# A change to a kernel

A Trainium2 kernel in raw Bass. Each change is traced through the code before it is run; then its result is given, and at the end why.

## The inputs

The reference program's inputs, by name, type and shape:

~~~text
x: float32 [64, 128, 256]
ctx_768: float32 [64, 128, 192]
L0_xattn_w_q: float32 [256, 1024]
L0_xattn_w_k: float32 [192, 1024]
L0_xattn_w_v: float32 [192, 1024]
L0_xattn_w_o: float32 [1024, 256]
L0_xattn_b_o: float32 [256]
L0_ffn_gate: float32 [256, 8]
L0_ffn_W1: float32 [8, 256, 512]
L0_ffn_b1: float32 [8, 512]
L0_ffn_W2: float32 [8, 512, 256]
L0_ffn_b2: float32 [8, 256]
~~~

## The kernel

This version passes the check below. Parts that the changes do not touch are left out, as marked.

~~~python
from contextlib import ExitStack
import numpy as np
import concourse.bass as bass
from concourse import mybir
F32, F32R, I32, BF16 = mybir.dt.float32, mybir.dt.float32r, mybir.dt.int32, mybir.dt.bfloat16
ALU = mybir.AluOpType
ACT = mybir.ActivationFunctionType
AX = mybir.AxisListType
P = 128
HEAD = 64
EPS_LN = 1e-5
GUARD = 1e-12
TOP = 2
BIG = float(1 << 17)
EARLIER, PREV, CUR, NEXT = "earlier", "prev", "cur", "next"
class Signal:
    def __init__(self, sem, events, pairs):
        self.sem, self.events, self.pairs = sem, events, pairs
    def present(self, it):
        last = {EARLIER: self.pairs + 1, PREV: self.pairs, CUR: self.pairs - 1, NEXT: self.pairs - 2}
        first = {EARLIER: 2, PREV: 1, CUR: 0, NEXT: -1}
        return [name for name, of in self.events if first[of] <= it <= last[of]]
    def before(self, it):
        return sum(len(self.present(j)) for j in range(-1, it))
# ... lines 25 to 30 left out
def wait(engine, signal, it, name, back=0):
    value = signal.at(it, name)
    if isinstance(value, int):
        value -= back
        if value > 0:
            engine.wait_ge(signal.sem, value)
    else:
        engine.wait_ge(signal.sem, value - back)
def program(nc, x, ctx, w_q, w_k, w_v, w_o, b_o, gate, W1, b1, W2, b2, out):
    tokens, D = x.shape
    C = ctx.shape[1]
    INNER = w_q.shape[1]
    HEADS = INNER // HEAD
    E, _, H = W1.shape
    PAIRS = tokens // (2 * P)
    HALF = HEADS // 2
    CHUNKS = INNER // P
    SCALE = HEAD ** -0.5
    DC = D // P
# ... lines 50 to 68 stand in the diff
    assert len(A_EVENTS) % A_BANKS == 0
    HI_EVENTS = [e for e in A_EVENTS if e[0][0] in "tqk"]
    UNITS = [(f"u{n}", CUR) for n in range(8)]
    LATE = [("u6", PREV), ("u7", PREV)] + [(f"u{n}", CUR) for n in range(6)]
    NEAR = [("u7", PREV)] + [(f"u{n}", CUR) for n in range(7)]
    LAST = [("u5", PREV), ("u6", PREV), ("u7", PREV)] + [(f"u{n}", CUR) for n in range(5)]
    ex = ExitStack()
    with ex:
        def sem(name):
            return ex.enter_context(nc.semaphore(name))
        def signal(name, events):
            return Signal(sem(name), events, PAIRS)
        psum = [ex.enter_context(nc.psum_tensor(f"bank_{n}", [P, 512], F32))
                for n in ("a0", "a1", "a2", "s0", "s1", "t0", "t1", "v")]
        bank_a, bank_s, bank_t, bank_v = psum[0:3], psum[3:5], psum[5:7], psum[7]
        def sb_in(stack):
            return lambda name, shape, dt=F32: stack.enter_context(nc.sbuf_tensor(name, shape, dt))
        keep = sb_in(ex)
        ident = keep("ident", [P, P])
        before = keep("before", [P, E, E])
        run = keep("run", [P, E])
        region0 = keep("region0", [P, E])
        RAWS = 5
        UNIT = 1024
        STEPS = 4
# ... lines 94 to 105 left out
        with ExitStack() as a:
# ... lines 107 to 123 left out
            xres = sb("xres", [P, 2, D])
# ... lines 125 to 133 left out
            rows = sb("rows", [P, 2, ROW])
# ... lines 135 to 143 left out
            g_neg, g_log, g_exp = small("g_neg"), small("g_log", E), small("g_exp", E)
# ... lines 145 to 150 left out
            slot = sb("slot", [P, 2, 2], I32)
            def wide(t, n):
                return t.rearrange("p (m o) -> p m o", o=1).to_broadcast([P, t.shape[1], n])
            w_hi, w_lo = sem("w_hi"), sem("w_lo")
            zeroed = sem("zeroed")
            x_in, c_in, r_in, x1_out = sem("x_in"), sem("c_in"), sem("r_in"), sem("x1_out")
            sent = sem("sent")
            a_full, a_done = signal("a_full", A_EVENTS), signal("a_done", A_EVENTS)
            a_hi = signal("a_hi", HI_EVENTS)
            s_full, s_low, s_exp = signal("s_full", UNITS), signal("s_low", UNITS), signal("s_exp", UNITS)
# ... lines 161 to 176 stand in the diff
                WEIGHTS.append(([w[P:C, :], w[P:C, :]], d2[:, :], None))
            for c in range(0, CHUNKS, 4):
                WEIGHTS.append(([w_o[c * P:(c + 4) * P, :].rearrange("(c p) d -> p c d", p=P)],
# ... lines 180 to 186 stand in the diff
            stage_more = sb("stage_more", [P, NW - RAWS, 1024])
            def raw_of(n, like=None):
                raw = stage[:, n * UNIT:(n + 1) * UNIT] if n < RAWS else stage_more[:, n - RAWS, :]
# ... lines 190 to 199 left out
            def has(it, of):
                first, last = {EARLIER: (2, PAIRS + 1), PREV: (1, PAIRS), CUR: (0, PAIRS - 1), NEXT: (-1, PAIRS - 2)}[of]
                return not isinstance(it, int) or first <= it <= last
# ... lines 203 to 225 left out
                def body(it):
                    if has(it, NEXT) and not (isinstance(it, int) and it < 0):
                        wait(sp, ln1_step, it - 1, "ln1")
                        wait(sp, a_full, it - 1, "q00")
                        load_x(it)
                    if has(it, PREV):
                        wait(sp, a_done, it, "o1")
                        dst = out[bass.ds((it - 1) * (2 * P), 2 * P), :].rearrange("(b p) d -> p b d", p=P)
                        sp.dma_start(dst, x1[:, :, :]).then_inc(x1_out, 16)
                    if has(it, CUR):
                        src = x[bass.ds(it * (2 * P), 2 * P), :].rearrange("(b p) d -> p b d", p=P)
                        sp.dma_start(xres[:, :, :], src).then_inc(r_in, 16)
# ... lines 238 to 250 left out
            def _(pool):
# ... lines 252 to 263 left out
                pool.iota(expert_no[:, :], [[1, E]], base=0, channel_multiplier=0,
                          allow_small_or_imprecise_dtypes=True).then_inc(made, 1)
                pool.iota(pad[:, :, D], [[P, 2]], base=tokens, channel_multiplier=1,
                          allow_small_or_imprecise_dtypes=True).then_inc(made, 1)
                pool.iota(run[:, :], [[REGION, E]], base=0, channel_multiplier=0,
                          allow_small_or_imprecise_dtypes=True).then_inc(made, 1)
                pool.iota(region0[:, :], [[REGION, E]], base=0, channel_multiplier=0,
                          allow_small_or_imprecise_dtypes=True).then_inc(made, 1)
                pool.wait_ge(made, 15)
                pool.affine_select(out=ident[:, :], in_=ident[:, :], compare_op=ALU.not_equal, fill=1.0,
                                   base=0, pattern=[[-1, P]], channel_multiplier=1).then_inc(made, 1)
                pool.affine_select(out=upper[:, :], in_=upper[:, :], compare_op=ALU.is_ge, fill=1.0,
                                   base=0, pattern=[[-1, P]], channel_multiplier=1).then_inc(made, 1)
                pool.affine_select(out=before[:, :, :], in_=before[:, :, :], compare_op=ALU.is_ge, fill=1.0,
                                   base=0, pattern=[[-1, E], [1, E]], channel_multiplier=0).then_inc(made, 1)
                pool.wait_ge(made, 18)
                def rstd_of(it, k):
                    if k == 0:
                        wait(pool, ln1_step, it, "agg1")
                    else:
                        wait(pool, dve_step, it, "agg2")
                    pool.tensor_tensor(shifted[:, k, :], mean_var[:, k, :, 1], eps[:, :],
                                       ALU.add).then_inc(pool_step.sem, 1)
                    wait(pool, pool_step, it, f"shift{k + 1}")
                    pool.tensor_tensor(rstd[:, k, :], shifted[:, k, :], mhalf[:, :],
                                       ALU.pow).then_inc(pool_step.sem, 1)
                def norm(it, n):
                    wait(pool, s_inv, it + 1 if n == 7 else it, f"u{n}")
                    pool.tensor_tensor(prob[:, n % 4, :, :], prob[:, n % 4, :, :], wide(inv[:, n % 4, :], P),
# ... lines 293 to 321 stand in the diff
                                           bo[:, :].rearrange("p (o d) -> p o d", o=1).to_broadcast([P, 2, D]),
                                           ALU.add).then_inc(pool_step.sem, 1)
                def zero_keys():
                    wait(pool, pool_step, -1, "rstd1")
# ... lines 326 to 330 left out
                pool.dma_start(lists[E * REGION:E * REGION + TILE, :].rearrange("(b p) d -> p b d", p=P),
                               pad[:, :, :]).then_inc(sent, 16)
                iterations(pool, body)
                pool.wait_ge(sent, 64 * PAIRS + 16)
            @block.scalar
            def _(act):
# ... lines 337 to 369 left out
                def hi_out(it, name, n):
                    wait(act, v_full, it, name)
                    c = 4 * (n // 4) + 2 * (n % 2)
                    act.activation(ot[0][:, (n % 4) // 2, c:c + 2, :],
                                   bank_v[:, 0:2 * P].rearrange("p (c q) -> p c q", c=2), ACT.Copy).then_inc(v_hi.sem, 1)
                def body(it):
                    for n in range(8):
                        if isinstance(it, int) and (it, n) in WHEN:
                            prepare(*WHEN[it, n])
                        late, of = LATE[n]
                        if has(it, of):
                            copy_t(it, late, (n - 2) % 8)
                        if has(it, CUR):
                            exps(it, n)
                        for name, o in A_SLOTS[n]:
                            if (name, o) in HI_EVENTS and has(it, o):
# ... lines 386 to 392 stand in the diff
                            last.then_inc(g_exps.sem, 1)
                iterations(act, body)
            @block.vector
            def _(dve):
                def prepare(first, last):
                    for n in range(first, last):
# ... lines 399 to 404 left out
                        dve.tensor_tensor(lo, raw, hi.bitcast(F32), ALU.subtract).then_inc(w_lo, 1)
                done, routes = dve_step.sem, route_step.sem
                steps = (ln1_step.sem, dve_step.sem)
                def after_step(it, name):
                    wait(dve, dve_step, it, name)
# ... lines 410 to 416 left out
                def second_part(it, name):
# ... lines 418 to 458 left out
                def low_out(it, name, n):
                    wait(dve, v_hi, it - 1 if n == 5 else it, name)
                    c = 4 * (n // 4) + 2 * (n % 2)
                    dve.tensor_tensor(ot[1][:, (n % 4) // 2, c:c + 2, :],
                                      bank_v[:, 0:2 * P].rearrange("p (c q) -> p c q", c=2),
                                      ot[0][:, (n % 4) // 2, c:c + 2, :].bitcast(F32),
                                      ALU.subtract).then_inc(v_lo.sem, 1)
# ... lines 466 to 468 left out
                def aggregate(k):
                    for b in range(2):
                        last = dve.bn_aggr(mean_var[:, k, b, :], stats[:, k, b, :])
                    last.then_inc(steps[k], 1)
                def normalise(it, k, src, dst):
                    wait(dve, pool_step, it, f"rstd{k + 1}")
                    for b in range(2):
                        last = dve.tensor_scalar(dst[b], src[:, b, :], mean_var[:, k, b, 0:1], rstd[:, k, b:b + 1],
                                                 ALU.subtract, ALU.mult)
                    last.then_inc(steps[k], 1)
                def gate_scores(it):
# ... lines 480 to 486 stand in the diff
                    last.then_inc(routes, 1)
                    wait(dve, route_step, it, "g_best")
                    dve.scalar_tensor_tensor(g_sum[:, :], g_best[:, :, 0], GUARD, g_best[:, :, 1],
                                             ALU.max, ALU.add).then_inc(routes, 1)
                    for b in range(2):
                        last = dve.max_index(g_where[:, b, :], g_best[:, b, :], g_exp[:, b, :])
                    last.then_inc(routes, 1)
                    wait(dve, route_step, it, "g_sum")
                    dve.reciprocal(g_inv[:, :], g_sum[:, :]).then_inc(routes, 1)
                    wait(dve, route_step, it, "g_where")
                    for b in range(2):
                        each = expert_no[:, :].rearrange("p (o e) -> p o e", o=1).to_broadcast([P, TOP, E])
                        last = dve.tensor_tensor(g_one[:, b, :, :], each, wide(g_where[:, b, 0:TOP], E), ALU.is_equal)
                    last.then_inc(routes, 1)
                    wait(dve, route_step, it, "g_one")
                    dve.tensor_tensor(g_mask[:, :, :], g_one[:, :, 0, :], g_one[:, :, 1, :], ALU.add).then_inc(routes, 1)
                def gate_weights(it):
                    wait(dve, route_step, it, "g_mask")
                    dve.tensor_tensor(g_sel[:, :, :], g_mask[:, :, :], g_exp[:, :, :], ALU.mult).then_inc(routes, 1)
                    wait(dve, route_step, it, "g_sel")
                    dve.tensor_tensor(rows[:, :, D + 1:ROW], g_sel[:, :, :], wide(g_inv[:, :], E),
                                      ALU.mult).then_inc(routes, 1)
                def slots_of(it):
                    wait(dve, a_done, it, "f0")
                    for b in range(2):
                        place = p_pos[:, b, :].rearrange("p (o e) -> p o e", o=1).to_broadcast([P, TOP, E])
                        last = dve.tensor_tensor(p_one[:, b, :, :], g_one[:, b, :, :], place, ALU.mult)
                    last.then_inc(routes, 1)
                    wait(dve, route_step, it, "p_one")
                    dve.tensor_reduce(p_slot[:, :, :], p_one[:, :, :, :], AX.X, ALU.add).then_inc(routes, 1)
                    wait(dve, route_step, it, "p_slot")
                    dve.tensor_copy(slot[:, :, :], p_slot[:, :, :]).then_inc(routes, 1)
                def body(it):
# ... lines 520 to 568 stand in the diff
                def three(dst, stat, move, start, stop):
                    for m, (s, r) in enumerate(((0, 1), (1, 0), (0, 0))):
# ... lines 571 to 576 left out
                        last = pe.transpose(bank_t[n % 2][:, h * P:(h + 1) * P], prob[:, n % 4, h, :], ident[:, :])
                    last.then_inc(t_full.sem, 1)
# ... lines 579 to 585 stand in the diff
                        last = three(bank_s[n % 2][:, k * 2 * P:(k + 1) * 2 * P],
                                     [qt[s][:, g, c, b * P:(b + 1) * P] for s in range(2)],
                                     [kt[s][:, g, b, c, :, :].rearrange("p s k -> p (s k)") for s in range(2)], True, True)
                    last.then_inc(s_full.sem, 1)
# ... lines 590 to 598 stand in the diff
                    before_it = LAST[(n + 2) % 8][0]
# ... lines 600 to 607 left out
                def product(it, name):
                    dst = a_bank(it, name)
                    kind, k = name[0], int(name[-1])
                    wait(pe, a_done, it, name, A_BANKS)
                    if kind == "t":
                        wait(pe, ln1_step, it, "ln1")
# ... lines 614 to 650 left out
                    elif kind == "y":
                        wait(pe, dve_step, it, "ln2")
# ... lines 653 to 659 stand in the diff
                                                 start=c == 0, stop=c == DC - 1)
# ... lines 661 to 670 left out
                def body(it):
                    for n in range(8):
# ... lines 673 to 681 stand in the diff
                            pe.wait_ge(const, 32)
                        late, of = LATE[n]
                        if has(it, of):
                            transposes(it, late, (n - 2) % 8)
                        if has(it, CUR):
# ... lines 687 to 692 stand in the diff
                pe.wait_ge(made, 18)
                iterations(pe, body)
# ... lines 695 to 701 stand in the diff
            b1t = sb("b1t", [P, E * HC])
            b2_all = sb("b2_all", [P, E * D])
            one = lambda name, *shape, dt=F32: sb(name, [1, *shape], dt)
            count = one("count", E)
# ... lines 706 to 710 left out
            expert_f, offset_f, row_f, row_c = (one("expert_f", TILES), one("offset_f", TILES),
                                                one("row_f", TILES), one("row_c", TILES))
# ... lines 713 to 718 stand in the diff
                names = "abc"[:len(shape)]
# ... lines 720 to 722 left out
            ysum = in_stage(UNIT + STEPS * 2 * ROW, STEPS, 2, D)
# ... lines 724 to 730 left out
            bank_x, bank_h, bank_y = psum[0:2], [psum[2:4], psum[4:6]], psum[6:8]
# ... lines 732 to 740 left out
            def wait_split(engine, n):
                who, count = splitter(n)
                engine.wait_ge(stage_lo[who], count)
            stage_hi, stage_lo = sem("stage_hi"), {"dve": sem("stage_lo_dve"), "pool": sem("stage_lo_pool")}
            bias_in, bias_full, bias_done = sem("bias_in"), sem("bias_full"), sem("bias_done")
            table, numbered, padded = sem("table"), sem("numbered"), sem("padded")
            x_tile = [sem(f"x_tile{n}") for n in range(STEPS)]
# ... lines 748 to 762 stand in the diff
                sp.dma_start(b1_rows[:, :], b1.rearrange("e (c p) -> (e c) p", p=P)).then_inc(bias_in, 16)
                sp.dma_start(b2_all[:, :], b2.rearrange("e d -> (e d)").rearrange("(o n) -> o n", o=1)
                             .to_broadcast([P, E * D])).then_inc(bias_in, 16)
                sp.wait_ge(table, 1)
                for e in range(E):
                    end = sp.value_load(end_of[0:1, e:e + 1], min_val=e * REGION, max_val=e * REGION + tokens)
# ... lines 769 to 780 stand in the diff
                        row = sp.value_load(row_of[0:1, bass.ds(j, 1)], min_val=0, max_val=E * REGION)
                        sp.dma_start(xs[:, u, :, :], lists[bass.ds(row, TILE), :].rearrange("(b p) d -> p b d", p=P)
                                     ).then_inc(x_tile[u], 16)
                tiles(sp, body)
            @block.gpsimd
# ... lines 786 to 818 stand in the diff
                    act.wait_ge(stage_in[n % RAWS], 16 * (n // RAWS + 1))
                    act.activation(part_of(n, 0), staged(n, parts), ACT.Copy).then_inc(stage_hi, 1)
                    m = n + RAWS - 2
                    if RAWS <= m < len(STAGED):
                        wait_split(act, n - 2)
                        act.dma_start(staged(m, STAGED[m][2]), STAGED[m][0]).then_inc(stage_in[m % RAWS], 16)
                def x_part(j, u):
                    act.wait_ge(x_full, j + 1)
                    act.activation(xst[0][:, u % 2, :, :], bank_x[u % 2][:, :].rearrange("p (c t) -> p c t", c=DC),
                                   ACT.Copy).then_inc(x_hi, 1)
                def set_weights(j, u):
                    e = act.value_load(weights_of[0:1, bass.ds(j, 1)], min_val=0, max_val=(E - 1) * SPAN)
# ... lines 831 to 836 stand in the diff
                    act.activation(hidt[0][:, u % 2, at, :], hid[:, at, :], ACT.Copy).then_inc(h_hi, 1)
# ... lines 838 to 856 stand in the diff
                    for n in range(first, last):
# ... lines 858 to 863 left out
                def next_step(instruction):
                    instruction.then_inc(table, 1)
                    dve.wait_ge(table, next(t))
                dve.tensor_copy(end_of[:, :], run[0:1, :]).then_inc(table, 1)
# ... lines 868 to 872 left out
                next_step(dve.tensor_tensor(ahead_m[:, :, :], before[0:1, :, :],
                                            tiles_f[:, :].rearrange("p (o f) -> p o f", o=1).to_broadcast([1, E, E]),
                                            ALU.mult))
# ... lines 876 to 882 stand in the diff
                next_step(dve.tensor_reduce(expert_f[:, :], past[:, :, :], AX.X, ALU.add))
                next_step(dve.tensor_scalar(expert_of[:, :], expert_f[:, :], float(E - 1), None, ALU.min))
                next_step(dve.tensor_scalar(weights_of[:, :], expert_f[:, :], float(E - 1), float(SPAN),
                                            ALU.min, ALU.mult))
                next_step(dve.tensor_tensor(past[:, :, :], past[:, :, :], per_tile(jump[:, :]), ALU.mult))
                next_step(dve.tensor_reduce(offset_f[:, :], past[:, :, :], AX.X, ALU.add))
# ... lines 889 to 895 stand in the diff
                def x_part(j, u):
                    dve.wait_ge(x_hi, j + 1)
# ... lines 898 to 904 stand in the diff
                    dve.tensor_copy(number[:, u, :], xs[:, u, :, D]).then_inc(tagged, 1)
# ... lines 906 to 913 left out
                def h_part(j, u, half):
                    dve.wait_ge(h_hi, 2 * j + 1 + half)
                    at = slice(half * HC // 2, (half + 1) * HC // 2)
                    dve.tensor_tensor(hidt[1][:, u % 2, at, :], hid[:, at, :], hidt[0][:, u % 2, at, :].bitcast(F32),
# ... lines 918 to 948 stand in the diff
                    for m, (s, r) in enumerate(((0, 1), (1, 0), (0, 0))):
                        last = pe.matmul(dst, stat[s], move[r], start=start and m == 0, stop=stop and m == 2)
                    return last
                def turn_x(j, u):
                    if isinstance(j, int):
                        pe.wait_ge(x_tile[u], 16 * (j // STEPS + 1))
                    else:
                        pe.wait_ge(x_tile[u], (j - u) * (16 // STEPS) + 16)
# ... lines 957 to 973 left out
                def down(j, u, e):
                    pe.wait_ge(h_lo, 2 * (j + 1))
                    for b in range(2):
                        for c in range(HC):
                            last = three(bank_y[u % 2][:, b * D:(b + 1) * D],
# ... lines 979 to 999 stand in the diff
def kernel(x, ctx_768, L0_xattn_w_q, L0_xattn_w_k, L0_xattn_w_v, L0_xattn_w_o, L0_xattn_b_o, L0_ffn_gate,
# ... lines 1001 to 1004 left out
    B, S, D = x.shape
# ... lines 1006 to 1017 left out
~~~

## The check

Each version is built for the chip and then run in the instruction-level simulator with its race detector on. The run must end, and the outputs must be finite and agree with the reference within bounds. A version can fail by a data race, a semaphore race, a deadlock, NaN or inf, wrong values, a read of memory that it has not written, or a refusal by the build. The simulator fills memory that was never written with NaN and refuses most reads of bytes that still belong to an earlier tile.

## Change 1, to the kernel above

~~~diff
--- before.py
+++ after.py
@@ -50,19 +50,19 @@
     HC = H // P
     TILE = 2 * P
     REGION = tokens + TILE
-    TILES = TOP * tokens // TILE + E
+    TILES = (TOP * tokens + E * (TILE - 1)) // TILE
     ROW = D + 1 + E
-    assert C == P + HEAD and D == 2 * P and HEADS == 16 and TILES % 2 == 0 and PAIRS >= 4
+    assert C == P + HEAD and D == 2 * P and HEADS == 16 and PAIRS >= 4
     lists = nc.dram_tensor("lists", ((E + 1) * REGION, ROW), F32, kind="Internal").ap()
     A_SLOTS = [
-        [("v00", CUR), ("o0", PREV)],
-        [("q10", CUR), ("k10", CUR), ("f0", EARLIER), ("f1", EARLIER)],
-        [("v01", CUR), ("o1", PREV)],
-        [("q11", CUR), ("k11", CUR), ("v10", CUR)],
-        [("v11", CUR), ("t0", NEXT), ("t1", NEXT)],
-        [("y0", PREV), ("y1", PREV), ("q00", NEXT)],
-        [("k00", NEXT), ("q01", NEXT), ("l0", PREV)],
-        [("k01", NEXT)],
+        [("q10", CUR), ("k10", CUR), ("l0", EARLIER)],
+        [("o0", PREV)],
+        [("k11", CUR), ("q11", CUR)],
+        [("f0", EARLIER), ("f1", EARLIER), ("v10", CUR), ("v11", CUR), ("t0", NEXT), ("t1", NEXT)],
+        [("o1", PREV)],
+        [("q00", NEXT), ("k00", NEXT)],
+        [("q01", NEXT), ("v00", NEXT)],
+        [("y0", PREV), ("y1", PREV), ("k01", NEXT), ("v01", NEXT)],
     ]
     A_EVENTS = [e for slot in A_SLOTS for e in slot]
     A_BANKS = 3
@@ -161,16 +161,14 @@
             s_inv, s_norm = signal("s_inv", NEAR), signal("s_norm", UNITS)
             t_full, t_copy = signal("t_full", LATE), signal("t_copy", LATE)
             v_full, v_hi, v_lo = signal("v_full", LATE), signal("v_hi", LATE), signal("v_lo", LAST)
-            dve_step = signal("dve_step", [(s, PREV) for s in (
-                "bn2_0", "bn2_1", "agg2", "ln2", "g_neg")])
+            dve_step = signal("dve_step", [("g_neg", EARLIER)] + [(s, PREV) for s in ("bn2_0", "bn2_1", "agg2", "ln2")])
             route_step = signal("route_step", [(s, EARLIER) for s in (
                 "g_best", "g_sum", "g_where", "g_inv", "g_one", "g_mask", "g_sel", "g_w", "p_one", "p_slot", "slot")])
             ln1_step = signal("ln1_step", [("bn1_0", NEXT), ("bn1_1", NEXT), ("agg1", NEXT), ("ln1", NEXT)])
             pool_step = signal("pool_step", [
-                ("ids", EARLIER),
-                ("shift1", NEXT), ("rstd1", NEXT), ("shift2", PREV), ("rstd2", PREV), ("xres", CUR)])
+                ("shift1", NEXT), ("rstd1", NEXT), ("ids", EARLIER), ("shift2", PREV), ("rstd2", PREV), ("xres", CUR)])
             routed = signal("routed", [("routed", EARLIER)])
-            g_exps = signal("g_exps", [("g_exp", PREV)])
+            g_exps = signal("g_exps", [("g_exp", EARLIER)])
             WEIGHTS = [([w_q[c * P:(c + 1) * P, :]], wq[0][:, c, :], wq[1][:, c, :]) for c in range(DC)]
             for w, d, d2 in ((w_k, wk, wk2), (w_v, wv, wv2)):
                 WEIGHTS.append(([w[0:P, :]], d[0][:, :], d[1][:, :]))
@@ -180,7 +178,7 @@
                                 wo[0][:, c:c + 4, :], wo[1][:, c:c + 4, :]))
             NW = len(WEIGHTS)
             Q_READY, K_READY, V_READY = DC, DC + 2, DC + 4
-            WHEN = {(-1, 4): (0, Q_READY), (-1, 5): (Q_READY, K_READY), (-1, 7): (K_READY, V_READY),
+            WHEN = {(-1, 4): (0, Q_READY), (-1, 5): (Q_READY, K_READY), (-1, 6): (K_READY, V_READY),
                     (0, 4): (V_READY, NW)}
             assert INNER == 4 * D == 1024
             w_raw = [sem(f"w_raw{n}") for n in range(NW)]
@@ -293,29 +291,29 @@
                                        ALU.mult).then_inc(s_norm.sem, 1)
                 def body(it):
                     for n in range(8):
-                        if n == 2 and has(it, NEXT):
+                        if n == 1 and has(it, NEXT):
                             rstd_of(it, 0)
                             if isinstance(it, int) and it == -1:
                                 zero_keys()
                                 pool.wait_ge(const, 32)
-                        if n == 3 and has(it, PREV):
-                            rstd_of(it, 1)
-                        if n == 1 and has(it, EARLIER):
+                        if n == 3 and has(it, EARLIER):
                             pool.wait_ge(sent, (it - 2) * 64 + 16)
                             pool.tensor_tensor(rows[:, :, D], rows[:, :, D], step_id[:, :],
                                                ALU.add).then_inc(pool_step.sem, 1)
-                        if has(it, CUR):
-                            norm(it, n)
-                        if n == 2 and has(it, EARLIER):
+                        if n == 5 and has(it, PREV):
+                            rstd_of(it, 1)
+                        if n == 4 and has(it, EARLIER):
                             wait(pool, route_step, it, "slot")
                             wait(pool, pool_step, it, "ids")
                             pool.tensor_tensor(spare[:, 1:2], spare[:, 0:1], spare[:, 0:1],
                                                ALU.mult).then_inc(routed.sem, 1)
-                        if n in (2, 3) and has(it, EARLIER):
+                        if n in (4, 5) and has(it, EARLIER):
                             for k in range(TOP):
                                 pool.indirect_dma_start(
-                                    lists, bass.IndirectOffsetOnAxis(ap=slot[:, n - 2, k:k + 1], axis=0),
-                                    rows[:, n - 2, :], None).then_inc(sent, 16)
+                                    lists, bass.IndirectOffsetOnAxis(ap=slot[:, n - 4, k:k + 1], axis=0),
+                                    rows[:, n - 4, :], None).then_inc(sent, 16)
+                        if has(it, CUR):
+                            norm(it, n)
                     if has(it, CUR):
                         pool.wait_ge(r_in, (it + 1) * 16)
                         pool.tensor_tensor(xres[:, :, :], xres[:, :, :],
@@ -386,7 +384,7 @@
                                 hi_part(it, name)
                         if has(it, of):
                             hi_out(it, late, (n - 2) % 8)
-                        if n == 7 and has(it, PREV):
+                        if n == 1 and has(it, EARLIER):
                             wait(act, dve_step, it, "g_neg")
                             for b in range(2):
                                 last = act.activation(g_exp[:, b, :], g_log[:, b, :], ACT.Exp, bias=g_neg[:, b:b + 1])
@@ -480,7 +478,7 @@
                     wait(dve, a_done, it, "l0")
                     dve.tensor_reduce(g_neg[:, :], g_log[:, :, :], AX.X, ALU.max, negate=True).then_inc(done, 1)
                 def gate_top(it):
-                    wait(dve, g_exps, it - 1, "g_exp")
+                    wait(dve, g_exps, it, "g_exp")
                     dve.tensor_copy(g_turn[:, :], g_exp[:, :, 0])
                     for b in range(2):
                         last = dve.max(g_best[:, b, :], g_exp[:, b, :])
@@ -520,49 +518,43 @@
                     for n in range(8):
                         if isinstance(it, int) and (it, n) in WHEN:
                             prepare(*WHEN[it, n])
-                        name, of = LAST[n]
-                        if has(it, of) and n in (0, 2):
-                            low_out(it, name, (n - 3) % 8)
                         if has(it, CUR):
                             lowest(it, n)
-                        name, of = LAST[n]
-                        if has(it, of) and n not in (0, 2):
-                            low_out(it, name, (n - 3) % 8)
-                        if n == 2 and has(it, NEXT):
+                        if n == 1 and has(it, NEXT):
                             wait(dve, ln1_step, it, "bn1_1")
-                        if n == 3 and has(it, PREV):
+                        if n == 5 and has(it, PREV):
                             after_step(it, "bn2_1")
                         name, of = NEAR[n]
                         if has(it, of):
                             inverse(it, name, (n - 1) % 8)
-                        if n == 2 and has(it, NEXT):
+                        if n == 1 and has(it, NEXT):
                             aggregate(0)
-                        if n == 3 and has(it, PREV):
+                        if n == 5 and has(it, PREV):
                             aggregate(1)
-                        if n == 1 and has(it, PREV):
-                            second_part(it, "o0")
-                        if n == 7 and has(it, PREV):
-                            second_part(it, "l0")
+                        name, of = LAST[n]
+                        if has(it, of):
+                            low_out(it, name, (n - 3) % 8)
+                        if n == 1 and has(it, EARLIER):
+                            gate_top(it)
+                            gate_weights(it)
+                        for name, of in A_SLOTS[n]:
+                            if has(it, of):
+                                second_part(it, name)
+                        if n == 0 and has(it, EARLIER):
                             gate_scores(it)
-                        if n == 1 and has(it, NEXT):
+                        if n == 0 and has(it, NEXT):
                             dve.wait_ge(x_in, (it + 2) * 16)
                             statistics(0, xin)
-                        if n == 3 and has(it, NEXT):
+                        if n == 2 and has(it, NEXT):
                             normalise(it, 0, xin, [xn[:, 0, :], xn[:, 1, :]])
-                        for name, of in A_SLOTS[n]:
-                            if has(it, of) and name not in ("o0", "l0"):
-                                second_part(it, name)
-                        if n == 2 and has(it, PREV):
+                        if n == 3 and has(it, EARLIER):
+                            slots_of(it)
+                        if n == 4 and has(it, PREV):
                             wait(dve, a_done, it, "o1")
                             statistics(1, x1)
-                        if n == 4 and has(it, PREV):
+                        if n == 6 and has(it, PREV):
                             dve.wait_ge(sent, (it - 1) * 64 + 16)
                             normalise(it, 1, x1, [rows[:, b, 0:D] for b in range(2)])
-                        if n == 0 and has(it, EARLIER):
-                            gate_top(it)
-                            gate_weights(it)
-                        if n == 1 and has(it, EARLIER):
-                            slots_of(it)
                 iterations(dve, body)
             @block.tensor
             def _(pe):
@@ -579,7 +571,7 @@
                 def scores(it, n):
                     g, b = n // 4, (n % 4) // 2
                     if n % 4 < 2:
-                        wait(pe, a_done, it if g else it - 1, f"k{g}{n % 4}")
+                        wait(pe, a_done, it if g else it - 1, "q11" if n == 5 else f"k{g}{n % 4}")
                     wait(pe, s_exp, it, f"u{n}", 2)
                     for k in range(2):
                         c = 2 * (n % 2) + k
@@ -590,9 +582,9 @@
                 def values(it, name, n):
                     g, b = n // 4, (n % 4) // 2
                     if g == 0:
-                        wait(pe, a_done, it, f"v0{b}")
+                        wait(pe, a_done, it - 1, f"v0{b}")
                     elif n < 6:
-                        wait(pe, a_done, it, "v10")
+                        wait(pe, a_done, it, f"v1{b}")
                     else:
                         wait(pe, a_done, it - 1, "v11")
                     wait(pe, t_copy, it, name)
@@ -653,7 +645,7 @@
                         for c in range(DC):
                             last = pe.transpose(dst[:, c * P:(c + 1) * P], rows[:, k, c * P:(c + 1) * P], ident[:, :])
                     elif kind == "l":
-                        wait(pe, a_done, it, "y1")
+                        wait(pe, a_done, it - 1, "y1")
                         for b in range(2):
                             for c in range(DC):
                                 last = pe.matmul(dst[:, b * E:(b + 1) * E], yt[:, b, c, :], gate_sb[:, c, :],
@@ -673,9 +665,8 @@
                         if isinstance(it, int) and it == -1 and n == 5:
                             pe.wait_ge(w_lo, Q_READY)
                         if isinstance(it, int) and it == -1 and n == 6:
-                            pe.wait_ge(w_lo, K_READY)
+                            pe.wait_ge(w_lo, V_READY)
                         if isinstance(it, int) and it == 0 and n == 0:
-                            pe.wait_ge(w_lo, V_READY)
                             pe.wait_ge(zeroed, 4)
                         if isinstance(it, int) and it == 1 and n == 0:
                             pe.wait_ge(w_lo, NW)
@@ -687,6 +678,8 @@
                             scores(it, n)
                         for name, o in A_SLOTS[n]:
                             if has(it, o):
+                                if isinstance(it, int) and it == -1 and name == "k00":
+                                    pe.wait_ge(w_lo, K_READY)
                                 product(it, name)
                         if has(it, of):
                             values(it, late, (n - 2) % 8)
@@ -695,7 +688,8 @@
         with ExitStack() as stack:
             sb = sb_in(stack)
             SPAN = DC * H
-            assert TILES % STEPS == 0 and SPAN == HC * D == 1024 and RAWS == 5 and E * HC <= P
+            FULL = (TILES - 1) // STEPS * STEPS
+            assert 1 < TILES - FULL <= STEPS and SPAN == HC * D == 1024 and RAWS == 5 and E * HC <= P
             w1 = [sb(f"w1_{s}", [P, E * SPAN], F32R) for s in "hl"]
             w2 = [sb(f"w2_{s}", [P, E * SPAN], F32R) for s in "hl"]
             b1_rows = sb("b1_rows", [E * HC, P])
@@ -713,6 +707,8 @@
             expert_of = one("expert_of", TILES, dt=I32)
             weights_of = one("weights_of", TILES, dt=I32)
             row_of = one("row_of", TILES, dt=I32)
+            opens, laps, need_of = one("opens", TILES), one("laps", TILES), one("need_of", TILES, dt=I32)
+            half_no = one("half_no", 1 + (TILES + 1) // 2 * 2)
             end_of = one("end_of", E, dt=I32)
             def in_stage(first, *shape):
                 view = stage[:, first:first + int(np.prod(shape))]
@@ -748,15 +744,21 @@
             x_full, x_hi, x_lo, tagged = sem("x_full"), sem("x_hi"), sem("x_lo"), sem("tagged")
             w_set, turned = sem("w_set"), sem("turned")
             h_full, h_relu, h_hi, h_lo = sem("h_full"), sem("h_relu"), sem("h_hi"), sem("h_lo")
-            y_full, y_biased, y_weighted, added = sem("y_full"), sem("y_biased"), sem("y_weighted"), sem("added")
+            y_full, y_scaled, y_ready = sem("y_full"), sem("y_scaled"), sem("y_ready")
+            added = [sem(f"added{k}") for k in range(2)]
             def due(engine, s, value):
                 if not isinstance(value, int) or value > 0:
                     engine.wait_ge(s, value)
+            def landed_from(engine, j, u):
+                if not isinstance(j, int) or j >= STEPS:
+                    engine.wait_ge(added[u % 2], (j - u) * 16 + (u // 2 + 1 - STEPS // 2) * 32)
             def tiles(engine, body):
-                body(0, False)
-                with engine.Fori(1, TILES // STEPS - 1) as it:
-                    body(it * STEPS, False)
-                body(TILES - STEPS, True)
+                body(0, STEPS)
+                with engine.Fori(1, FULL // STEPS) as it:
+                    body(it * STEPS, STEPS)
+                body(FULL, TILES - FULL)
+            def present(j):
+                return not isinstance(j, int) or j < TILES
             block = stack.enter_context(nc.Block())
             @block.sync
             def _(sp):
@@ -769,12 +771,12 @@
                     sp.dma_start(lists[bass.ds(end, TILE), :].rearrange("(b p) d -> p b d", p=P),
                                  pad[:, :, :]).then_inc(padded, 16)
                 sp.wait_ge(padded, 16 * E)
-                sp.wait_ge(table, 18)
+                sp.wait_ge(table, 21)
                 for n in range(len(STAGED)):
                     if n + RAWS >= len(STAGED) and n % RAWS in (1, 2, 3):
                         wait_split(sp, n)
-                def body(j0, last):
-                    for u in range(STEPS):
+                def body(j0, count):
+                    for u in range(count):
                         j = j0 + u
                         due(sp, x_full, j + 1 - STEPS)
                         due(sp, tagged, j + 1 - STEPS)
@@ -786,33 +788,33 @@
             def _(pool):
                 pool.iota(tile_no[:, :], [[1, TILES]], base=0, channel_multiplier=0,
                           allow_small_or_imprecise_dtypes=True).then_inc(numbered, 1)
+                pool.iota(half_no[:, 1:], [[1, (TILES + 1) // 2], [0, 2]], base=0, channel_multiplier=0,
+                          allow_small_or_imprecise_dtypes=True).then_inc(numbered, 1)
                 pool.memset(turn[:, :], 0.0).then_inc(turned, 1)
                 for n in range(len(STAGED)):
                     if splitter(n)[0] == "pool":
                         pool.wait_ge(stage_hi, n + 1)
                         pool.tensor_tensor(part_of(n, 1), staged(n, STAGED[n][2]), part_of(n, 0).bitcast(F32),
                                            ALU.subtract).then_inc(stage_lo["pool"], 1)
-                def weigh(j, u):
-                    pool.wait_ge(y_biased, j + 1)
-                    for b in range(2):
-                        pool.tensor_tensor(ysum[:, u, b, :], ysum[:, u, b, :],
-                                           tag[:, u, b:b + 1].to_broadcast([P, D]), ALU.mult).then_inc(y_weighted, 1)
                 def add(j, u):
+                    if not isinstance(j, int) or j > 1:
+                        pool.wait_ge(added[u % 2], (j - u) * 16 + u // 2 * 32)
+                    if not isinstance(j, int) or j > 0:
+                        landed = pool.value_load(need_of[0:1, bass.ds(j, 1)], min_val=32, max_val=16 * TILES)
+                        pool.wait_ge(added[(u + 1) % 2], landed)
                     pool.wait_ge(turned, j + 1)
-                    pool.wait_ge(y_weighted, 2 * (j + 1))
-                    due(pool, added, j * 32)
+                    pool.wait_ge(y_ready, j + 1)
                     pool.tensor_tensor(turn[:, 1:2], turn[:, 0:1], turn[:, 0:1], ALU.mult).then_inc(turned, 1)
                     for b in range(2):
                         pool.indirect_dma_start(out, bass.IndirectOffsetOnAxis(ap=number[:, u, b:b + 1], axis=0),
-                                                ysum[:, u, b, :], None, compute_op=ALU.add).then_inc(added, 16)
-                def body(j0, last):
-                    for u in range(STEPS):
-                        weigh(j0 + u, u)
-                        if u > 0 or not isinstance(j0, int) or j0 > 0:
-                            add(j0 + u - 1, (u - 1) % STEPS)
+                                                ysum[:, u, b, :], None, compute_op=ALU.add).then_inc(added[u % 2], 16)
+                def body(j0, count):
+                    for u in range(count):
+                        add(j0 + u, u)
+                pool.wait_ge(table, 21)
                 tiles(pool, body)
-                add(TILES - 1, STEPS - 1)
-                pool.wait_ge(added, 32 * TILES)
+                for k in range(2):
+                    pool.wait_ge(added[k], (TILES + 1 - k) // 2 * 32)
             @block.scalar
             def _(act):
                 for n, (_, _, parts) in enumerate(STAGED):
@@ -831,6 +833,14 @@
                     for s in range(2):
                         act.activation(wst[s][u % 2], w1[s][:, bass.ds(e, SPAN)].bitcast(F32), ACT.Copy)
                     act.activation(bst[:, u % 2, :], b1t[:, bass.ds(e // (SPAN // HC), HC)], ACT.Copy).then_inc(w_set, 1)
+                def weigh(j, u):
+                    act.wait_ge(tagged, j + 1)
+                    act.wait_ge(y_full, j + 1)
+                    landed_from(act, j, u)
+                    for b in range(2):
+                        last = act.activation(ysum[:, u, b, :], bank_y[u % 2][:, b * D:(b + 1) * D], ACT.Copy,
+                                              scale=tag[:, u, b:b + 1])
+                    last.then_inc(y_scaled, 1)
                 def h_part(j, u, half):
                     act.wait_ge(h_relu, 2 * j + 1 + half)
                     at = slice(half * HC // 2, (half + 1) * HC // 2)
@@ -838,19 +848,22 @@
                 for n in range(len(STAGED) - RAWS, len(STAGED)):
                     wait_split(act, n)
                 act.wait_ge(bias_done, 1)
-                act.wait_ge(table, 18)
-                def body(j0, last):
+                act.wait_ge(table, 21)
+                def body(j0, count):
                     if isinstance(j0, int) and j0 == 0:
                         for u in range(2):
                             x_part(u, u)
                             set_weights(u, u)
-                    for u in range(STEPS):
+                    for u in range(count):
                         h_part(j0 + u, u, 0)
                         h_part(j0 + u, u, 1)
-                        if not last or u < STEPS - 2:
+                        if u > 0 or not isinstance(j0, int) or j0 > 0:
+                            weigh(j0 + u - 1, (u - 1) % STEPS)
+                        if present(j0 + u + 2):
                             x_part(j0 + u + 2, u)
                             set_weights(j0 + u + 2, u)
                 tiles(act, body)
+                weigh(TILES - 1, (TILES - 1) % STEPS)
             @block.vector
             def _(dve):
                 def split(first, last):
@@ -876,7 +889,7 @@
                 next_step(dve.tensor_reduce(ahead[:, :], ahead_m[:, :, :], AX.X, ALU.add))
                 next_step(dve.tensor_tensor(upto[:, :], ahead[:, :], tiles_f[:, :], ALU.add))
                 next_step(dve.tensor_scalar(jump[:, :], tiles_f[:, :], -float(TILE), float(REGION), ALU.mult, ALU.add))
-                dve.wait_ge(numbered, 1)
+                dve.wait_ge(numbered, 2)
                 per_tile = lambda v: v.rearrange("p (o e) -> p o e", o=1).to_broadcast([1, TILES, E])
                 next_step(dve.tensor_tensor(past[:, :, :], tile_no[:, :].rearrange("p (j o) -> p j o", o=1)
                                             .to_broadcast([1, TILES, E]), per_tile(upto[:, :]), ALU.is_ge))
@@ -889,7 +902,10 @@
                 next_step(dve.scalar_tensor_tensor(row_f[:, :], tile_no[:, :], float(TILE), offset_f[:, :],
                                                    ALU.mult, ALU.add))
                 next_step(dve.tensor_scalar(row_c[:, :], row_f[:, :], float(E * REGION), None, ALU.min))
-                dve.tensor_copy(row_of[:, :], row_c[:, :]).then_inc(table, 1)
+                next_step(dve.tensor_copy(row_of[:, :], row_c[:, :]))
+                next_step(dve.tensor_tensor(opens[:, 1:TILES], expert_f[:, 1:TILES], expert_of[:, 0:TILES - 1], ALU.is_gt))
+                next_step(dve.tensor_tensor(laps[:, 1:TILES], opens[:, 1:TILES], half_no[:, 1:TILES], ALU.add))
+                dve.tensor_scalar(need_of[:, 1:TILES], laps[:, 1:TILES], 1.0, 32.0, ALU.max, ALU.mult).then_inc(table, 1)
                 split(RAWS, len(STAGED))
                 dve.wait_ge(bias_full, 1)
                 dve.tensor_copy(b1t[:, :], bank_y[0][:, 0:E * HC]).then_inc(bias_done, 1)
@@ -898,7 +914,7 @@
                     dve.tensor_tensor(xst[1][:, u % 2, :, :], bank_x[u % 2][:, :].rearrange("p (c t) -> p c t", c=DC),
                                       xst[0][:, u % 2, :, :].bitcast(F32), ALU.subtract).then_inc(x_lo, 1)
                 def tags(j, u):
-                    due(dve, added, (j + 1 - STEPS) * 32)
+                    landed_from(dve, j, u)
                     dve.wait_ge(x_full, j + 1)
                     e = dve.value_load(expert_of[0:1, bass.ds(j, 1)], min_val=0, max_val=E - 1)
                     dve.tensor_copy(tag[:, u, :], xs[:, u, :, bass.ds(e + (D + 1), 1)].rearrange("p b o -> p (b o)"))
@@ -918,31 +934,30 @@
                                       ALU.subtract).then_inc(h_lo, 1)
                 def bias2(j, u):
                     e = dve.value_load(expert_of[0:1, bass.ds(j, 1)], min_val=0, max_val=E - 1)
-                    dve.wait_ge(y_full, j + 1)
-                    due(dve, added, (j + 1 - STEPS) * 32)
+                    dve.wait_ge(y_scaled, j + 1)
                     for b in range(2):
-                        last = dve.tensor_tensor(ysum[:, u, b, :], bank_y[u % 2][:, b * D:(b + 1) * D],
-                                                 b2_all[:, bass.ds(e * D, D)], ALU.add)
-                    last.then_inc(y_biased, 1)
+                        last = dve.scalar_tensor_tensor(ysum[:, u, b, :], b2_all[:, bass.ds(e * D, D)],
+                                                        tag[:, u, b:b + 1], ysum[:, u, b, :], ALU.mult, ALU.add)
+                    last.then_inc(y_ready, 1)
                 dve.wait_ge(bias_in, 32)
                 for n in range(len(STAGED) - 3, len(STAGED)):
                     wait_split(dve, n)
-                def body(j0, last):
+                def body(j0, count):
                     if isinstance(j0, int) and j0 == 0:
                         x_part(0, 0)
                         x_part(1, 1)
-                    for u in range(STEPS):
+                    for u in range(count):
                         relu(j0 + u, u, 0)
                         relu(j0 + u, u, 1)
                         h_part(j0 + u, u, 0)
                         h_part(j0 + u, u, 1)
-                        if not last or u < STEPS - 2:
+                        if present(j0 + u + 2):
                             x_part(j0 + u + 2, u)
                         tags(j0 + u, u)
                         if u > 0 or not isinstance(j0, int) or j0 > 0:
                             bias2(j0 + u - 1, (u - 1) % STEPS)
                 tiles(dve, body)
-                bias2(TILES - 1, STEPS - 1)
+                bias2(TILES - 1, (TILES - 1) % STEPS)
             @block.tensor
             def _(pe):
                 def three(dst, stat, move, start, stop):
@@ -979,21 +994,21 @@
                                          [hidt[s][:, u % 2, c, b * P:(b + 1) * P] for s in range(2)],
                                          [w2[s][:, bass.ds(e + c * D, D)] for s in range(2)], c == 0, c == HC - 1)
                     last.then_inc(y_full, 1)
-                def body(j0, last):
+                def body(j0, count):
                     if isinstance(j0, int) and j0 == 0:
                         turn_x(0, 0)
                         turn_x(1, 1)
                         up(0, 0)
-                    for u in range(STEPS):
+                    for u in range(count):
                         e = place(j0 + u)
-                        if not last or u < STEPS - 2:
+                        if present(j0 + u + 2):
                             turn_x(j0 + u + 2, (u + 2) % STEPS)
-                        if not last or u < STEPS - 1:
+                        if present(j0 + u + 1):
                             up(j0 + u + 1, (u + 1) % STEPS)
                         down(j0 + u, u, e)
                 pe.wait_ge(bias_in, 32)
                 pe.transpose(bank_y[0][:, 0:E * HC], b1_rows[:, :], ident[0:E * HC, 0:E * HC]).then_inc(bias_full, 1)
-                pe.wait_ge(table, 18)
+                pe.wait_ge(table, 21)
                 for n in range(len(STAGED) - 3, len(STAGED)):
                     wait_split(pe, n)
                 tiles(pe, body)
~~~

### Trace

1. Hunks in order.
 - `TILES` becomes `(TOP*tokens + E*255)//256`. `A_SLOTS` is reordered; l0 becomes EARLIER, v00 and v01 become NEXT.
 - `dve_step`, `pool_step` and `g_exps` event lists change. V weights are prepared at (-1, 6).
 - Pool: rstd, ids and scatter move to other slots; `norm` comes after them. ACT: `g_exp` moves to n == 1 EARLIER. DVE: the body is reordered.
 - PE: waits in `scores`, `values`, "l" and the weight waits change.
 - Second block: `FULL`, `opens`, `laps`, `need_of`, `half_no`; `added` is split into two semaphores; the table count is 21; `weigh` moves to ACT; `bias2` becomes a fused DVE op; the tail body has fewer tiles.

2. A events. New slot sizes 3+1+2+6+1+2+2+4 = 21, old 2+4+2+3+3+3+3+1 = 21, and 21 % 3 = 0. Iteration -1 now has 8 events (t0 t1 q00 k00 q01 v00 k01 v01), iteration 0 has 14. `a_bank` is not printed. Iteration 0 of the old version also had 14, so the mapping already had to follow a count that is no multiple of 3.

3. Do `scores` waits still cover both operands? u0 waits k00 of it-1, after q00. u1 waits k01, after q01. u4 waits k10, after q10. Slot 2 is now k11, q11, and u5 waits "q11", the later one.

4. Overwrites of q and k. q10 in slot 0 replaces what u4 and u6 of the last pair read. ACT runs `exps(it, 0)` and DVE `lowest(it, 0)` first; both follow PE's u0 scores, and matmuls complete in order. k00 NEXT in slot 5 replaces what u0 and u2 read, which is past.

5. V tiles. v00 NEXT is written in slot 6, read by u0 and u1 (PE n=2, 3). v01 in slot 7 is read by u2 and u3 (n=4, 5). v10 and v11 in slot 3 were last read by u4 to u7 PREV, ending at n=1. DVE's `low_out` of u0 precedes slot 3's second parts, and that of u3 precedes slot 6's. The read side: `wait(pe, a_done, it - 1, f"v0{b}")` and `f"v1{b}"` name the writing iteration.

6. Transposed inputs. t0 and t1 follow q11, k11, v10 and v11 on PE, so `a_full` of t0 implies those reads ended. xn is written at DVE n=2 and read at PE n=3 behind "ln1".

7. `ot`. o0 reads it at PE n=1; `hi_out` of u0 overwrites at n=2 behind `v_full` u0. o1 runs in slot 4, and `values` of u2 follows it in the same PE slot, so `hi_out` of u2 follows o1.

8. Gate path. y0 and y1 of pair p are in iteration p+1, l0 in p+2, and the wait is y1 of it-1. DVE: l0, `gate_scores` (g_neg), then at n=4 to 6 bn2_0, bn2_1, agg2, ln2, matching `dve_step`. Pool order: shift1, rstd1 (n=1), ids (n=3), shift2, rstd2 (n=5), xres. That matches too.

9. Is there a cycle at n=1? `gate_top` waits for ACT's exp, after `hi_out` of u7, which needs `values` of u7, which needs the bank released by `low_out` of u6. DVE issues `low_out` before `gate_top`, and o0 needs only slot 0 results plus u5. No cycle.

10. A cycle through Pool? `norm(3)` needs DVE's n=4 inverse, so the "slot" wait at Pool n=4 asks for DVE n=3, already past. `norm(4)` needs DVE's n=5 inverse, then agg2 follows with no Pool need. DVE n=6 waits rstd2 and `sent`; Pool issues both before `norm(5)`. At it=2 the wait is 80 = 16 + 64, exactly the pad plus pair 0. The rows are then free.

11. Startup. At -1, PE n=5 waits Q_READY, k00 waits K_READY, n=6 waits V_READY. DVE reaches `prepare` at n=6 after k00, which needs only K_READY from its n=5. This clears.

12. Tiles. The most tiles needed is floor((2·tokens + 255E)/256), the new value. With the old count a multiple of 4, TILES % 4 = 3. Taking 39 as an example: FULL = 36, bodies at 0, 4..32 and 36 with 3 tiles. `present(38)` is true at u=0 and false after. The final `weigh` and `bias2` use u=2.

13. `need_of`. half_no[j] = (j-1)//2. Opposite-parity tiles before j number (j+1)//2 = half_no + 1, demanded when the expert changes. Otherwise j-1 may be in flight; within one expert a token occurs once, so rows are distinct. Do empty tiles repeat pad rows? There expert_f = E exceeds expert_of = E-1, so `opens` is 1 each time. j=1 and j=2 give 32 by the max. At j=38 the top is 19·32 = 608, below 624.

14. Shared `added[k]`: could the next tile's increments fill a count? Pool waits for all same-parity tiles before issuing j, (j-u)·16 + (u//2)·32, so only one tile per semaphore is in flight. `landed_from` at j=4 gives 64-32 = 32: tile 0 complete, and tile 2 starts only after it. It closes; final counts are 20·32 and 19·32 for 39 tiles.

15. PSUM: what frees `bank_y` now that ACT reads it? PE's `down(j)` waits `h_lo` of j, issued by DVE after `bias2(j-2)`, which waits `y_scaled` of `weigh(j-2)`. The read precedes the write.

16. `tag` and `ysum`: ACT waits `tagged`, attached to the DVE copy after the tag copy on a FIFO engine. Rewriting tag and number waits for tile j-4's DMA. The value is b2·tag + y·tag, as required. ACT's [P,1] scale operand is a legal pointer operand.

17. Table: 18 + opens, laps, need = 21, matching every wait; `numbered` 2 matches two iotas. The `t` iterator is not printed, nor is the builder's treatment of a two-level iota pattern (20×2 for 39 tiles) over a flat row. Mixed F32/I32 in `opens` is converted by VectorE. New space is a few one-row tiles.

18. Phase-two cycle check: ACT `weigh(j-1)` needs `down(j-1)`, which needs `h_lo` of j-1 and, before it, `up(j)`, whose x and weights were set one body earlier. Nothing there waits on ACT's current body.

19. Weighing: no fault followed from printed lines. The riskiest new access is the pair of accumulating scatters in flight together, closed by `need_of` with `opens`. Next is ACT's read of `bank_y`, closed by `dve.wait_ge(y_scaled, j + 1)`. A pass is expected.

Verdict before the run: it passes the check (chance of passing: 77 in 100).

### Result

The version passed the check. It also gave the right result on a Trainium2 chip.

## Why change 1 passed

A near version deadlocked:

~~~text
DeadlockException: Deadlock detected!
simulate(): machine quiescent with 26 timeline(s) still parked — deadlock:
  Core 0: PE waits for DVE, DVE waits for PE.
  The program has branches, so an instruction said to be still to come may never run.
  Core 0: PE is stuck at I-2393 (Matmult, kernel.py:647): a_done (Sem116) is 42 and must be >= 59. DVE I-1150 (TensorSca
~~~

From that version to this one:

~~~diff
--- before.py
+++ after.py
@@ -521,15 +521,18 @@
                         if has(it, CUR):
                             lowest(it, n)
+                        if n == 1 and has(it, NEXT):
+                            wait(dve, ln1_step, it, "bn1_1")
+                        if n == 5 and has(it, PREV):
+                            after_step(it, "bn2_1")
                         name, of = NEAR[n]
                         if has(it, of):
                             inverse(it, name, (n - 1) % 8)
+                        if n == 1 and has(it, NEXT):
+                            aggregate(0)
+                        if n == 5 and has(it, PREV):
+                            aggregate(1)
                         name, of = LAST[n]
                         if has(it, of):
                             low_out(it, name, (n - 3) % 8)
-                        if n == 1 and has(it, NEXT):
-                            dve.wait_ge(x_in, (it + 2) * 16)
-                            statistics(0, xin)
-                            wait(dve, ln1_step, it, "bn1_1")
-                            aggregate(0)
                         if n == 1 and has(it, EARLIER):
                             gate_top(it)
@@ -540,4 +543,7 @@
                         if n == 0 and has(it, EARLIER):
                             gate_scores(it)
+                        if n == 0 and has(it, NEXT):
+                            dve.wait_ge(x_in, (it + 2) * 16)
+                            statistics(0, xin)
                         if n == 2 and has(it, NEXT):
                             normalise(it, 0, xin, [xn[:, 0, :], xn[:, 1, :]])
@@ -547,6 +553,4 @@
                             wait(dve, a_done, it, "o1")
                             statistics(1, x1)
-                            after_step(it, "bn2_1")
-                            aggregate(1)
                         if n == 6 and has(it, PREV):
                             dve.wait_ge(sent, (it - 1) * 64 + 16)
@@ -642,5 +646,5 @@
                             last = pe.transpose(dst[:, c * P:(c + 1) * P], rows[:, k, c * P:(c + 1) * P], ident[:, :])
                     elif kind == "l":
-                        wait(pe, a_done, it, "y1")
+                        wait(pe, a_done, it - 1, "y1")
                         for b in range(2):
                             for c in range(DC):
~~~

The easiest place to break was the router matmul. `A_SLOTS` moves l0 to slot 0 as EARLIER, while y0 and y1 stay PREV, now in slot 7. Pair p is therefore transposed in iteration p+1 and scored in p+2. The line that keeps this right is `wait(pe, a_done, it - 1, "y1")`.

The near version has `it` there, so PE waits for `a_done` of a product that PE itself issues seven slots later. The message's numbers fit exactly. Iterations -1, 0 and 1 hold 8 + 14 + 18 = 40 events. At it = 2, q10 and k10 bring `a_done` to 42. y1 is the nineteenth of that iteration's 21 events, so its wait asks for 59: "is 42 and must be >= 59". DVE cannot reach it, likely because it waits for PE's l0. With `it - 1` the value is 22 + 16 = 38, already met at 42. The rule is plain program order in the code: an in-order engine may not wait on work behind it.

The near diff also moves `statistics` and `aggregate`, but the named wait needs only the "y1" line. Whether those moves matter alone is not run. Accumulating scatters of different tiles that could name the same row are kept apart by the `need_of` wait and the per-parity `added` semaphores; consecutive tiles of one expert may still be in flight together, on distinct rows. The result also held on the chip.

The trace in hindsight. Step 8 decided it: y in p+1, l0 in p+2, "the wait is y1 of it-1". It put no number on the wait; 38 against 42 closes it. Step 19 ranked the scatters and `bank_y` as riskiest instead.

Step 18 is false in "set one body earlier". `x_part(j0 + u + 2, u)` and `set_weights` for tile j run in ACT body j-2, two before body j, where `weigh(j-1)` stands. The conclusion survives.

Step 17 left the `t` iterator and the builder's view of the `half_no` iota pattern over a flat row open. The pass settles that both are accepted. Step 2 left `a_bank` unseen; it too works as called.

To carry over. When a stage moves to an earlier slot of a later iteration, recompute the value of each wait that names its producer, at the first trip where both exist, and compare it with the events issued before that wait.
